# LayerNorm epsilon folded into the bn_aggr input, last-key bias moved to the Scalar engine, and the set-up and rest-split work reordered across engines

A Trainium2 kernel in raw Bass, reviewed for correctness before it was run.

## The reference

~~~python
import numpy as np
import jax
import jax.numpy as jnp
def _softmax(x, axis=-1):
    return jax.nn.softmax(x, axis=axis)
def _gelu(x):
    return jax.nn.gelu(x, approximate=True)
def _silu(x):
    return jax.nn.silu(x)
def _sigmoid(x):
    return jax.nn.sigmoid(x)
def _layernorm(x, axis=-1, eps=1e-05):
    m = jnp.mean(x, axis=axis, keepdims=True)
    v = jnp.var(x, axis=axis, keepdims=True)
    return (x - m) / jnp.sqrt(v + eps)
def _scatter_add(tgt, idx, src, axis=0):
    return tgt.at[idx].add(src)
def _segment_sum(src, seg, n):
    return jax.ops.segment_sum(src, seg, n)
kernel_name = 'mk_xattn_seq_d1_seqx_r2_5eebc4'
def setup_inputs(seed: int=0):
    np.random.seed(seed)
    _w = jnp.asarray
    def _rec_inputs():
        import jax
        import jax.numpy as jnp
        _rk = jax.random.key(seed)
        x = -0.0009896 + 1 * jax.random.normal(jax.random.fold_in(_rk, 1), (2, 2048, 512), jnp.float32)
        _lenS = 2048 - jax.random.randint(jax.random.fold_in(_rk, 7), (2,), 0, max(1, 2048 // 4) + 1, jnp.int32)
        _lenS2 = 77 - jax.random.randint(jax.random.fold_in(_rk, 8), (2,), 0, max(1, 77 // 4) + 1, jnp.int32)
        _ctx_768P = jax.random.normal(jax.random.fold_in(_rk, 11), (2, 16, 384), jnp.float32)
        _ctx_768c = jax.random.dirichlet(jax.random.fold_in(_rk, 511), 0.3 * jnp.ones((16,), jnp.float32), (2, 77))
        _ctx_768t = jnp.einsum('bsk,bkd->bsd', _ctx_768c, _ctx_768P)
        _ctx_768t = _ctx_768t * jax.lax.rsqrt(jnp.mean(jnp.square(_ctx_768t)) + 1e-12) * 0.953939
        ctx_768 = 0.00095986 + 0.999812 * (_ctx_768t + 0.3 * jax.random.normal(jax.random.fold_in(_rk, 611), (2, 77, 384), jnp.float32))
        _validS = jnp.arange(2048)[None, :] < _lenS[:, None]
        _validS2 = jnp.arange(77)[None, :] < _lenS2[:, None]
        _causal = jnp.tril(jnp.ones((2048, 2048), dtype=bool))
        mask_BxS2_if1 = jnp.where(jnp.ones((2, 77), dtype=bool), 1, 0).astype(jnp.int32)
        return (x, ctx_768, mask_BxS2_if1)
    x, ctx_768, mask_BxS2_if1 = _rec_inputs()
    def _L0_xattn_setup():
        import jax, jax.numpy as jnp
        import numpy as np
        import math
        H = 8
        D = 512
        D_I = 512
        D_L = 384
        EPS = 1e-05
        key = jax.random.key(seed)
        ks = jax.random.split(key, 8)
        B, NQ, NK = (8, 196, 128)
        img_embed = jax.random.normal(ks[0], (B, NQ, D_I), dtype=jnp.float32)
        sent_embed = jax.random.normal(ks[1], (B, NK, D_L), dtype=jnp.float32)
        atten_mask = jnp.ones((B, NK), dtype=jnp.int32)
        Wq = jax.random.normal(ks[2], (D_I, H * D), dtype=jnp.float32) * (1.0 / math.sqrt(D_I))
        Wk = jax.random.normal(ks[3], (D_L, H * D), dtype=jnp.float32) * (1.0 / math.sqrt(D_L))
        Wv = jax.random.normal(ks[4], (D_L, H * D), dtype=jnp.float32) * (1.0 / math.sqrt(D_L))
        Wo = jax.random.normal(ks[5], (H * D, D_I), dtype=jnp.float32) * (1.0 / math.sqrt(H * D))
        gamma = jnp.ones((D_I,), dtype=jnp.float32)
        beta = jnp.zeros((D_I,), dtype=jnp.float32)
        return {'img_embed': img_embed, 'sent_embed': sent_embed, 'atten_mask': atten_mask, 'Wq': Wq, 'Wk': Wk, 'Wv': Wv, 'Wo': Wo, 'gamma': gamma, 'beta': beta}
    _L0_xattn_all = _L0_xattn_setup()
    _L0_xattn_in = {k: v for k, v in _L0_xattn_all.items() if k in ('Wq', 'Wk', 'Wv', 'Wo', 'gamma', 'beta')}
    del _L0_xattn_all
    return {'x': x, 'ctx_768': ctx_768, 'mask_BxS2_if1': mask_BxS2_if1, 'L0_xattn_Wq': _L0_xattn_in['Wq'], 'L0_xattn_Wk': _L0_xattn_in['Wk'], 'L0_xattn_Wv': _L0_xattn_in['Wv'], 'L0_xattn_Wo': _L0_xattn_in['Wo'], 'L0_xattn_gamma': _L0_xattn_in['gamma'], 'L0_xattn_beta': _L0_xattn_in['beta']}
def reference(x, ctx_768, mask_BxS2_if1, L0_xattn_Wq, L0_xattn_Wk, L0_xattn_Wv, L0_xattn_Wo, L0_xattn_gamma, L0_xattn_beta):
    import jax
    import jax.numpy as jnp
    def _L0_xattn_ref(img_embed, sent_embed, atten_mask, Wq, Wk, Wv, Wo, gamma, beta):
        import jax, jax.numpy as jnp
        import numpy as np
        import math
        H = 8
        D = 512
        D_I = 512
        D_L = 384
        EPS = 1e-05
        B = img_embed.shape[0]
        Q = (img_embed @ Wq).reshape(B, -1, H, D).transpose(0, 2, 1, 3)
        K = (sent_embed @ Wk).reshape(B, -1, H, D).transpose(0, 2, 1, 3)
        V = (sent_embed @ Wv).reshape(B, -1, H, D).transpose(0, 2, 1, 3)
        score = jnp.einsum('bhqd,bhkd->bhqk', Q, K) / math.sqrt(D)
        mask = (atten_mask != 0)[:, None, None, :]
        score = jnp.where(mask, score, -jnp.inf)
        attn = jax.nn.softmax(score, axis=-1)
        ctx = jnp.einsum('bhqk,bhkd->bqhd', attn, V).reshape(B, -1, H * D)
        out = ctx @ Wo + img_embed
        mu = jnp.mean(out, axis=-1, keepdims=True)
        var = jnp.var(out, axis=-1, keepdims=True)
        return (out - mu) * jax.lax.rsqrt(var + EPS) * gamma + beta
    x = _L0_xattn_ref(x, ctx_768, mask_BxS2_if1, L0_xattn_Wq, L0_xattn_Wk, L0_xattn_Wv, L0_xattn_Wo, L0_xattn_gamma, L0_xattn_beta)
    return x
_drawn_inputs = setup_inputs
def setup_inputs(seed=0):
    import zlib
    import numpy as np
    out = dict(_drawn_inputs(seed))
    spreads = {'L0_xattn_gamma': (1.0, 0.2), 'L0_xattn_beta': (0.0, 0.1)}
    factors = {}
    for name, (base, spread) in spreads.items():
        noise = np.random.default_rng([zlib.crc32(name.encode()), seed]).standard_normal(out[name].shape)
        drawn = base * np.exp(spread * noise) if base else spread * noise
        out[name] = jnp.asarray(drawn.astype(out[name].dtype))
    for name, factor in factors.items():
        out[name] = (out[name] * factor).astype(out[name].dtype)
    return out
~~~

## The kernel before

This version passed the check below.

Parts that the change does not touch are left out, as marked.

~~~python
from contextlib import ExitStack
import concourse.bass as bass
from concourse import mybir
F32 = mybir.dt.float32
F32R = mybir.dt.float32r
I32 = mybir.dt.int32
ALU = mybir.AluOpType
ACT = mybir.ActivationFunctionType
AX_X = mybir.AxisListType.X
P = 128
BANK = 512
EPS = 1e-5
DMA_INC = 16
HALF_LOWEST = -3.0e38
PAD_FROM = 96
STRIP = 32
class Shapes:
    def __init__(self, x_tiles, ctx_t, w_proj, w_out, mask):
        self.tiles = x_tiles.shape[0]
        self.model_t = x_tiles.shape[2]
        self.model = self.model_t * P
        self.ctx_t = ctx_t.shape[1]
# ... lines 23 to 44 left out
def build(nc, x_tiles, x_rows, ctx_t, wk, wq_t, wv, wo, mask, gamma, beta, out):
    s = Shapes(x_tiles, ctx_t, wk, wo, mask)
    T, H, USES = s.tiles, s.heads, 2 * s.heads
    W_RING, XT_RING, X_RING, OUT_RING = 3, 2, 3, 3
    CHUNK = 2
    CHUNKS = T // CHUNK
    WARM_UP = 8
    FREE_VW = 3
    FULL_PROJ, FULL_OUT = 3, 2
    RESTS_OF_VECTOR = (USES - 1,)
    STRIPS = P // STRIP
    NPAIRS = T // 2
    A11, A12, A22, S1, S2, S3, S4 = range(7)
    T1, T2, T4, T3 = range(4)
    PRODUCTS, SPLITS, COMBINED = 7, 4, 5
    KT = s.model_t // 2
    T_ORDER = (T1, T3, T2, T4)
    T_STEPS = {T1: 3, T3: 5, T2: 6, T4: 8}
    T_PARTS = [(n, b) for b in range(s.batches) for n in T_ORDER]
    t_no = {part: n + 1 for n, part in enumerate(T_PARTS)}
    assert CHUNK == 2 and s.per_batch % 2 == 0
    with ExitStack() as stack:
        def sb(name, shape, dt=F32):
            return stack.enter_context(nc.sbuf_tensor(name, shape, dt))
        def sem(name):
            return stack.enter_context(nc.semaphore(name))
        ctx_sb = sb("ctx_sb", [P, s.ctx_t, s.toks])
        with ExitStack() as early:
            ctx_rel = early.enter_context(nc.sbuf_tensor("ctx_rel", [P, s.ctx_t, s.kept_toks], F32))
            rel_split = early.enter_context(nc.sbuf_tensor("rel_split", [P, s.ctx_t, 2 * s.kept_toks], F32R))
# ... lines 75 to 85 left out
        with ExitStack() as late:
            def lt(name, shape, dt=F32):
                return late.enter_context(nc.sbuf_tensor(name, shape, dt))
# ... lines 89 to 98 left out
        with ExitStack() as raw:
            w_proj_sb = [raw.enter_context(nc.sbuf_tensor(f"w_proj{n}", [P, s.dim_t, s.ctx_t, P], F32))
                         for n in range(W_RING)]
            w_out_sb = [raw.enter_context(nc.sbuf_tensor(f"w_out{n}", [P, s.model_t, s.dim_t, P], F32))
# ... lines 103 to 106 left out
        with ExitStack() as spare:
            mask_bias = spare.enter_context(nc.sbuf_tensor("mask_bias", [P, s.batches, s.half], F32))
# ... lines 109 to 115 left out
        def vw_and_proj(name, n):
            with ExitStack() as early:
                early.enter_context(nc.sbuf_tensor(f"vw_first{n}", [P, FREE_VW, s.batches, s.model], F32R))
                w_proj_hi.append(early.enter_context(nc.sbuf_tensor(f"w_proj_hi{n}", [P, s.dim_t, s.ctx_t, P], F32R)))
            with ExitStack() as early:
                early.enter_context(nc.sbuf_tensor(f"vw_taken{n}", [P, FREE_VW, s.batches, s.model], F32R))
                if n == 0:
                    t_sb.extend(early.enter_context(nc.sbuf_tensor(f"t_sb{b}", [P, KT, s.kept_half], F32))
                                for b in range(s.batches + 1))
                else:
                    wo_lo_odd.append(early.enter_context(nc.sbuf_tensor("wo_lo_odd", [P, s.model_t, s.dim_t, P], F32R)))
# ... lines 127 to 129 left out
        with ExitStack() as spare:
            first_keys = spare.enter_context(nc.sbuf_tensor("first_keys", [P, s.dim_t, s.toks], F32))
# ... lines 132 to 139 left out
        with ExitStack() as early:
            strip_sb = [early.enter_context(nc.sbuf_tensor(f"strip_sb{n}", [P, s.model], F32)) for n in range(2)]
        c12 = sb("c12", [P, s.half])
        prob_rest = [sb(f"prob_rest{n}", [P, s.rest_rows]) for n in range(2)]
        sb("gap2", [P, 288 - 2 * s.rest_rows])
        prob1 = sb("prob1", [P, s.row])
        neg_max = [sb(f"neg_max{n}", [P, H]) for n in range(2)]
        sums = [sb(f"sums{n}", [P, H]) for n in range(2)]
        inv_sums = sb("inv_sums", [P, H])
        stats = sb("stats", [P, 1, 6])
        mean_var = [sb(f"mean_var{n}", [P, 2]) for n in range(2)]
        var_eps0 = sb("var_eps0", [P, 1])
        rstd0 = sb("rstd0", [P, 1])
        with ExitStack() as early:
            def et(name, shape, dt=F32):
                return early.enter_context(nc.sbuf_tensor(name, shape, dt))
            w_out_hi = [et("w_out_hi0", [P, s.model_t, s.dim_t, P], F32R), w_out_hi1]
            with ExitStack() as parts:
                second_keys = parts.enter_context(nc.sbuf_tensor("second_keys", [P, s.kept_row], F32))
# ... lines 159 to 171 left out
                   second_keys[:, :].rearrange("p (m k) -> p m k", m=s.dim_t)]
        pt_hi = [sb(f"pt_hi{n}", [P, s.key_t, P], F32R) for n in range(2)]
        pt_lo = [sb(f"pt_lo{n}", [P, s.key_t, P], F32R) for n in range(2)]
        sb("gap5", [P, s.model])
        centred = [sb(f"centred{n}", [P, s.model]) for n in range(2)]
        out_sb = [sb(f"out_sb{n}", [P, s.model]) for n in range(OUT_RING)]
        var_eps = [var_eps0, sb("var_eps1", [P, 1])]
        rstd = [rstd0, sb("rstd1", [P, 1])]
        stats_last = sb("stats_last", [P, 2, 6])
        pairs = [stack.enter_context(nc.psum_tensor(f"pair{n}", [P, 2, 512], F32)) for n in range(4)]
        ps_scores = pairs[1::-1]
        bank_a, bank_b = ps_scores[0][:, 0, :], ps_scores[0][:, 1, :]
        bank_d, bank_e = ps_scores[1][:, 0, :], ps_scores[1][:, 1, :]
        ps_pt = pairs[2]
        pt_blocks = ps_pt[:, :, :].rearrange("p a n -> p (a n)")[:, 0:s.key_t * P]\
# ... lines 187 to 190 left out
        HALF_HEADS = s.heads // 2
# ... lines 192 to 214 left out
        act_exp_a, act_seed, pe_open = sem("act_exp_a"), sem("act_seed"), sem("pe_open")
        dve_mask, dve_ctx_lo, dve_o_lo = sem("dve_mask"), sem("dve_ctx_lo"), sem("dve_o_lo")
        dve_kv_lo, dve_rest = sem("dve_kv_lo"), sem("dve_rest")
        dve_a_lo, dve_vw_lo = sem("dve_a_lo"), sem("dve_vw_lo")
        dve_max, dve_inv, dve_prob = sem("dve_max"), sem("dve_inv"), sem("dve_prob")
        dve_pt_lo, dve_resid, dve_stats, dve_mv = sem("dve_pt_lo"), sem("dve_resid"), sem("dve_stats"), sem("dve_mv")
        dve_ve, dve_rows, dve_t, dve_t_lo = sem("dve_ve"), sem("dve_rows"), sem("dve_t"), sem("dve_t_lo")
        dve_comb, dve_half_max = sem("dve_comb"), sem("dve_half_max")
        dve_rel, dve_first_keys, dve_last_key = sem("dve_rel"), sem("dve_first_keys"), sem("dve_last_key")
        dve_centred, dve_pad, dve_last = sem("dve_centred"), sem("dve_pad"), sem("dve_last")
        pool_const, pool_p_lo = sem("pool_const"), sem("pool_p_lo")
        pool_rstd, pool_out = sem("pool_rstd"), sem("pool_out")
        pool_sum, pool_xo_lo = sem("pool_sum"), sem("pool_xo_lo")
        pool_o_lo, pool_v_rest, pool_turned = sem("pool_o_lo"), sem("pool_v_rest"), sem("pool_turned")
        LAST = T - 1
        COLS = s.model // 2
        last_ab = ps_scores[0][:, :, 0:COLS]
        def halves_of(t):
            return t.rearrange("p (a n) -> p a n", a=2)
# ... lines 234 to 253 left out
        def kept_of(t):
            return t.rearrange("p (h k) -> p h k", k=s.keys)[:, :, 0:s.kept]
        def last_of(t):
            return t.rearrange("p (h k) -> p h k", k=s.keys)[:, :, s.kept]
        def by_batch(ap):
# ... lines 259 to 284 left out
        def by_vector(u):
            return u < H or u in RESTS_OF_VECTOR
        def values(u, k, low):
            at = low * s.toks + s.rest
            return kv_t[u % 2][:, k, at:at + P]
        def ends_of(rows, count):
            return bass.AP(rows.tensor, rows.offset,
                           [*rows.ap[:-1], [2 * s.keys, count], [2 * s.keys - s.rest, 2], [1, s.rest]])
        def rest_values(u, low):
            return ends_of(kv_t[u % 2][:, :, low * s.toks:(low + 1) * s.toks], 1)[:, :, 0, :, :].bitcast(F32)
        def mains_of(t):
# ... lines 296 to 326 left out
        def t_sum(n, b):
            return {T1: t_sb[2 * b][:, :, :], T3: sum_w, T2: sum_z, T4: t_sb[2 * b][:, :, :]}[n]
        t_steps = [right_steps(b) for b in range(s.batches)]
        def steps_of(n):
            at = T_ORDER.index(n)
            return range(T_STEPS[T_ORDER[at - 1]] if at else 0, T_STEPS[n])
        def t_done(n, b):
            ahead = [part for part in T_PARTS if t_no[part] <= t_no[n, b]]
            return sum(len(steps_of(m)) for m, _ in ahead)
        def batch_of(p):
            return 2 * p // s.per_batch
        kv_scale = [float(s.dim) ** -0.5] * H + [1.0] * H
        block = stack.enter_context(nc.Block())
        @block.sync
        def _(sp):
            xt_v = x_tiles.rearrange("t p k q -> p t (k q)")
            x_v = x_rows.rearrange("(t p) n -> p t n", p=P)
            def load_xt(c):
                if c < XT_RING:
                    sp.wait_ge(dve_first_keys, 2)
                else:
                    sp.wait_ge(act_xo_hi, SPLITS * (c - XT_RING + 1))
# ... lines 349 to 425 left out
        def _(pe):
# ... lines 427 to 444 left out
            def project_full(u):
                for m in range(s.dim_t):
                    half = m // 2
                    if u == 1 and m == 0:
                        pe.wait_ge(dve_rel, 1)
                    if u == H + 1 and m == 0:
                        pe.wait_ge(pool_turned, 2)
# ... lines 452 to 471 left out
            def out_product_full(u):
                if u == 0:
                    pe.wait_ge(dve_first_keys, 2)
                else:
                    wait_kv(u, 1)
# ... lines 477 to 542 left out
            def open_bank_a():
                taken = HALF_HEADS * s.slot
                pe.wait_ge(act_t_hi, len(T_PARTS))
                pe.wait_ge(dve_t_lo, len(T_PARTS))
                pe.matmul(bank_a[:, 0:taken], ones[:, 0:P], ones[:, 0:taken], start=True, stop=True)\
                  .then_inc(pe_open, 1)
# ... lines 549 to 606 left out
            def last_out_rows():
                b = LAST // s.per_batch
                pe.wait_ge(dve_pt_lo, LAST + 1)
                pe.wait_ge(act_x, 1)
                hi, lo = pt_hi[LAST % 2], pt_lo[LAST % 2]
# ... lines 612 to 669 left out
        def _(act):
# ... lines 671 to 674 left out
            def round_rel():
                act.wait_ge(dve_rel, 1)
                act.activation(rel_split[:, :, 0:s.kept_toks], ctx_rel[:, :, :], ACT.Copy).then_inc(act_ctx_hi, 1)
            def round_w_proj(u):
                act.wait_ge(ld_w_proj[u % W_RING], use_w_proj(u))
                if u >= FULL_PROJ + 2:
                    act.wait_ge(pe_proj, 2 * (u - 1))
                for half in range(2):
                    act.activation(half_cols(w_proj_hi[u % 2], half), half_cols(w_proj_sb[u % W_RING], half),
                                   ACT.Copy).then_inc(act_p_hi, 1)
            def round_w_out(u):
                act.wait_ge(ld_w_out[u % W_RING], use_w_out(u))
                if u > FULL_OUT:
                    act.wait_ge(pe_outp, 2 * (u - 1))
                for half in range(2):
                    act.activation(half_cols(w_out_hi[u % 2], half), half_cols(w_out_sb[u % W_RING], half),
                                   ACT.Copy).then_inc(act_o_hi, 1)
            def round_kv(u):
                if u >= 2:
# ... lines 694 to 696 left out
                for half in range(2):
                    act.wait_ge(pe_proj, 2 * u + half + 1)
                    act.activation(to[:, 2 * half:2 * half + 2, 0:toks], whole_proj(u, half),
                                   ACT.Copy, scale=kv_scale[u]).then_inc(act_kv_hi, 1)
            def take_out_product(u, half):
                act.wait_ge(pe_outp, 2 * u + half + 1)
                act.activation(head_cols(a_hi, half, u), by_batch(first(ps_outp[half], u)), ACT.Copy).then_inc(act_a_hi, 1)
            def split_vw(h):
                act.wait_ge(pe_outp, main_done(h))
                if h == 0:
                    act.wait_ge(pe_proj, 2 * H)
                elif h // 2 == FREE_VW:
                    act.wait_ge(dve_t_lo, t_no[T4, 0])
                    act.wait_ge(dve_t, t_done(T2, 1))
                for n in range(2):
                    act.activation(vw_half(vw_hi, h, n), ps_vw[n * s.main:(n + 1) * s.main, :], ACT.Copy)\
                       .then_inc(act_vw_hi, 1)
            def take_strips(h):
# ... lines 715 to 717 left out
                for g in range(STRIPS):
                    e = act.activation(strip_sb[h % 2][0:s.rest_toks, g * P:(g + 1) * P],
                                       ps_strips[g * STRIP:g * STRIP + s.rest_toks, :], ACT.Copy)
                e.then_inc(act_strip, 1)
            def split_rest(b):
                if b == 0:
                    for n in range(2):
                        act.wait_ge(ld_rest[n], DMA_INC * s.batches * (H // 2))
                    act.wait_ge(dve_pad, 2)
                act.activation(vw_hi[0:s.rest_rows, s.key_t - 1, b, :], rest_rows[0:s.rest_rows, b, :], ACT.Copy)\
                   .then_inc(act_vw_hi, 1)
            def seed(p):
                if p == 0:
                    act.wait_ge(pe_open, 1)
                    act.wait_ge(dve_rows, s.batches)
                else:
                    act.wait_ge(act_exp_a, p)
                act.activation(scores_a, mask_bias[:, batch_of(p), :].rearrange("p (h k) -> p h k", k=s.keys),
                               ACT.Copy).then_inc(act_seed, 1)
            def exps_first(p):
                i = 2 * p
# ... lines 739 to 758 left out
            def round_t(n, b):
                act.wait_ge(dve_t, t_done(n, b))
                act.activation(t_at(t_hi, a_hi, n, b), t_sum(n, b), ACT.Copy).then_inc(act_t_hi, 1)
            def round_blocks(p):
                c = p
# ... lines 764 to 770 left out
                act.activation(xo_hi[p % 2][:, A11:A12 + 1, :, :],
                               xt_in[c % XT_RING][:, 0, :].rearrange("p (b k q) -> p b k q", b=2, q=P),
                               ACT.Copy).then_inc(act_xo_hi, 1)
                act.activation(xo_hi[p % 2][:, A22, :, :], block_of(c, 1, 1), ACT.Copy).then_inc(act_xo_hi, 1)
            def round_sums(p):
                act.wait_ge(pool_sum, 4 * p + 2)
                act.activation(xo_hi[p % 2][:, S1:S2 + 1, :, :], x_sum[:, 0:2, :, :], ACT.Copy).then_inc(act_xo_hi, 1)
                act.wait_ge(pool_sum, 4 * p + 4)
                act.activation(xo_hi[p % 2][:, S3:S4 + 1, :, :], x_sum[:, 2:4, :, :], ACT.Copy).then_inc(act_xo_hi, 1)
            def copy_s1(p):
                act.wait_ge(pe_prod, PRODUCTS * p + 1)
                if p > 0:
                    act.wait_ge(dve_comb, COMBINED * (p - 1) + 1)
                act.activation(kept_heads(s1[:, :]), kept_a, ACT.Copy).then_inc(act_s1, 1)
            def split_pt(i):
                act.wait_ge(pe_pt, i + 1)
                if i >= 2:
                    act.wait_ge(pe_out, i - 1)
                act.activation(pt_hi[i % 2][:, :, :], pt_blocks, ACT.Copy).then_inc(act_pt_hi, 1)
            def scale(i):
                c = centred[i % 2][:, :]
                act.wait_ge(pool_rstd, i + 1)
                act.wait_ge(dve_centred, i + 1)
                act.activation(c, c, ACT.Copy, scale=rstd[i % 2][:, 0:1]).then_inc(act_scaled, 1)
            def scale_first_half(i):
                c = centred[i % 2][:, 0:COLS]
                act.wait_ge(pool_rstd, i + 1)
                act.wait_ge(dve_centred, i + 1)
                act.activation(c, c, ACT.Copy, scale=rstd[i % 2][:, 0:1]).then_inc(act_scaled, 1)
            def last_x():
                c = LAST // CHUNK
                act.wait_ge(ld_x[c % X_RING], use(c, X_RING))
                act.wait_ge(act_exp_a, NPAIRS)
                act.wait_ge(dve_comb, COMBINED * NPAIRS)
                act.activation(last_ab, halves_of(x_in[c % X_RING][:, LAST % CHUNK, :]), ACT.Copy).then_inc(act_x, 1)
            round_rel()
            round_kv(0)
            for u in range(USES):
# ... lines 809 to 839 left out
                elif u == H + 2:
                    round_t(T4, 0)
                elif u == H + 3:
                    round_t(T1, 1)
                elif u == H + 4:
                    round_t(T2, 1)
                elif u == H + 5:
                    round_t(T4, 1)
            copy_s1(0)
            split_rest(0)
            round_sums(1)
            exps_first(0)
            copy_s1(1)
            exps_second(0)
            split_pt(0)
            round_blocks(2)
            round_sums(2)
            exps_first(1)
            split_pt(1)
            split_rest(1)
            exps_second(1)
            for p in range(2, NPAIRS):
                a = 2 * p
                copy_s1(p)
                split_pt(a - 2)
                if p > 2:
                    scale(a - 4)
                if p + 1 < NPAIRS:
                    round_blocks(p + 1)
                    round_sums(p + 1)
                if p == 2:
                    scale(0)
                split_pt(a - 1)
                exps_first(p)
                scale(a - 3)
                exps_second(p)
            split_pt(T - 2)
            last_x()
            scale(T - 4)
            split_pt(T - 1)
            scale(T - 3)
            scale_first_half(T - 2)
            act.wait_ge(dve_last, 3)
            act.dma_start(out[LAST * P:T * P, COLS:s.model], out_sb[LAST % OUT_RING][:, COLS:s.model])\
               .then_inc(stored_last, DMA_INC)
        @block.vector
        def _(dve):
            def relate_ctx():
                dve.wait_ge(ld_ctx, DMA_INC)
                for b in range(s.batches):
                    keys = ctx_sb[:, :, b * s.keys:(b + 1) * s.keys]
                    base = keys[:, :, s.kept:s.keys].to_broadcast([P, s.ctx_t, s.kept])
                    mm = dve.tensor_tensor(ctx_rel[:, :, b * s.kept:(b + 1) * s.kept], keys[:, :, 0:s.kept], base,
                                           ALU.subtract)
                mm.then_inc(dve_rel, 1)
            def split_rel():
                dve.wait_ge(act_ctx_hi, 1)
                dve.tensor_tensor(rel_split[:, :, s.kept_toks:2 * s.kept_toks], ctx_rel[:, :, :],
                                  rel_split[:, :, 0:s.kept_toks].bitcast(F32), ALU.subtract).then_inc(dve_ctx_lo, 1)
            def relate_first_keys():
                for half in range(2):
# ... lines 901 to 904 left out
                    dve.tensor_tensor(by_batch(kv_full[0][:, tiles, :]), keys[:, :, :, 0:s.kept], base, ALU.subtract)\
                       .then_inc(dve_first_keys, 1)
            def bias_of_mask():
                dve.wait_ge(ld_mask, DMA_INC)
                dve.tensor_scalar(mask_low[:, :], mask_sb[:, :], 0.0, HALF_LOWEST, ALU.is_equal, ALU.mult)\
                   .then_inc(dve_mask, 1)
            def split_w_out(u):
                to = w_out_lo[u % W_RING] if u < H else values_lo(u)
# ... lines 913 to 953 left out
            def split_vw(h):
                for n in range(2):
                    dve.wait_ge(act_vw_hi, 2 * h + n + 1)
                    dve.tensor_tensor(vw_half(vw_lo, h, n), ps_vw[n * s.main:(n + 1) * s.main, :],
                                      vw_half(vw_hi, h, n).bitcast(F32), ALU.subtract).then_inc(dve_vw_lo, 1)
            def split_rest(b):
                dve.wait_ge(act_vw_hi, 2 * H + b + 1)
                dve.tensor_tensor(vw_lo[0:s.rest_rows, s.key_t - 1, b, :], rest_rows[0:s.rest_rows, b, :],
                                  vw_hi[0:s.rest_rows, s.key_t - 1, b, :].bitcast(F32), ALU.subtract)\
                   .then_inc(dve_vw_lo, 1)
            def clear_pad(v):
                dve.wait_ge(pe_proj, 2 * H)
                if v is vw_hi:
                    dve.wait_ge(dve_t_lo, len(T_PARTS))
                dve.memset(v[PAD_FROM:P, s.key_t - 1, :, :].bitcast(F32), 0.0).then_inc(dve_pad, 1)
            def bias_rows():
                dve.wait_ge(dve_mask, 1)
                for b in range(s.batches):
                    low = mask_low[:, b * s.keys:(b + 1) * s.keys].unsqueeze(1).to_broadcast([P, H // 2, s.keys])
                    dve.tensor_tensor(mask_bias[:, b, :].rearrange("p (h k) -> p h k", h=H // 2), low, low, ALU.add)\
                       .then_inc(dve_rows, 1)
            def right_sum(b, first, last):
                for k in range(first, last):
                    if k == 0:
                        dve.wait_ge(dve_a_lo, 2 * H)
                    if k == 0 and b > 0:
                        dve.wait_ge(dve_t_lo, t_no[T2, b - 1])
                    elif k == T_STEPS[T2]:
                        dve.wait_ge(dve_t_lo, t_no[T2, b])
                    if b or k:
                        dve.wait_ge(dve_t, b * T_STEPS[T4] + k)
                    to, x, y, op = t_steps[b][k]
                    dve.tensor_tensor(to, x, y, op).then_inc(dve_t, 1)
            def split_t(n, b):
                dve.wait_ge(act_t_hi, t_no[n, b])
                dve.tensor_tensor(t_at(t_lo, a_lo, n, b), t_sum(n, b),
                                  t_at(t_hi, a_hi, n, b).bitcast(F32), ALU.subtract).then_inc(dve_t_lo, 1)
            def combine_first(p):
                add_u2(p)
                add_w2(p)
            def add_u2(p):
                dve.wait_ge(pe_prod, PRODUCTS * p + 2)
                dve.wait_ge(act_s1, p + 1)
                if p > 0:
                    dve.wait_ge(dve_comb, COMBINED * p)
                dve.tensor_tensor(u2, bank_b[:, 0:s.kept_half], s1[:, :], ALU.add).then_inc(dve_comb, 1)
            def add_w2(p):
                dve.wait_ge(pe_prod, PRODUCTS * p + 3)
                dve.wait_ge(dve_comb, COMBINED * p + 1)
                dve.tensor_tensor(w2, bank_d[:, 0:s.kept_half], u2, ALU.add).then_inc(dve_comb, 1)
            def new_batch(p):
                return 2 * p % s.per_batch == 0
            def last_key_bias(p, heads):
                at = batch_of(p) * s.keys + s.kept
                return mask_low[:, at:at + 1].to_broadcast([P, heads])
            def combine_c22(p):
                dve.wait_ge(pe_prod, s3_done(p))
                dve.wait_ge(dve_comb, COMBINED * p + 2)
                if p > 0:
                    dve.wait_ge(act_exp, 2 * p)
                if new_batch(p):
                    low = last_key_bias(p, H)
                    dve.tensor_tensor(last_of(c2[:, :]), low, low, ALU.add).then_inc(dve_last_key, 1)
                dve.tensor_tensor(kept_of(c2[:, s.half:s.row]), kept_heads(bank_b[:, 0:s.kept_half]), kept_heads(w2),
                                  ALU.add).then_inc(dve_comb, 1)
            def max_of(to, src):
                return dve.tensor_reduce(to, src, AX_X, ALU.max, negate=True)
            def by_keys(t):
                return t.rearrange("p (h k) -> p h k", k=s.keys)
            def max_c11(p):
                a = 2 * p
                dve.wait_ge(pe_prod, c11_done(p))
                if p > 0:
                    dve.wait_ge(act_exp, a - 1)
                max_of(neg_max[a % 2][:, 0:HALF_HEADS], scores_a).then_inc(dve_half_max, 1)
            def combine_c12(p):
                a = 2 * p
                dve.wait_ge(pe_prod, PRODUCTS * p + 6)
                if p == 0:
                    dve.wait_ge(ld_rest[0], DMA_INC * s.batches * (H // 2))
                if new_batch(p):
                    low = last_key_bias(p, HALF_HEADS)
                    dve.tensor_tensor(last_of(c12[:, :]), low, low, ALU.add).then_inc(dve_last_key, 1)
                dve.tensor_tensor(kept_of(c12[:, :]), kept_heads(bank_d[:, 0:s.kept_half]), kept_heads(w2), ALU.add)\
                   .then_inc(dve_comb, 1)
                dve.wait_ge(dve_comb, COMBINED * p + 4)
                dve.wait_ge(dve_last_key, 2 * (batch_of(p) + 1))
                max_of(neg_max[a % 2][:, HALF_HEADS:H], by_keys(c12[:, :])).then_inc(dve_max, 1)
            def combine_c21(p):
                a = 2 * p
                dve.wait_ge(pe_prod, PRODUCTS * p + 7)
                dve.tensor_tensor(kept_of(c2[:, 0:s.half]), kept_heads(bank_b[:, 0:s.kept_half]), kept_heads(u2),
                                  ALU.add).then_inc(dve_comb, 1)
                dve.wait_ge(dve_comb, COMBINED * p + 5)
                dve.wait_ge(act_exp, a)
                max_of(neg_max[(a + 1) % 2][:, :], by_keys(c2[:, :])).then_inc(dve_max, 1)
            def normalise(i):
                inv = bank_e[:, 0:H]
                dve.wait_ge(act_exp, i + 1)
                if i > 0:
                    dve.wait_ge(dve_prob, i)
                dve.reciprocal(inv, sums[i % 2][:, :]).then_inc(dve_inv, 1)
# ... lines 1056 to 1068 left out
            def residual(i):
# ... lines 1070 to 1075 left out
                y = ps_out[:, i % 2, 0:s.model]
                dve.tensor_tensor(y, ps_out[:, i % 2, 0:s.model], x_in[c % X_RING][:, i % CHUNK, :], ALU.add)\
                   .then_inc(dve_resid, 1)
            def layer_norm(i):
                moments(i)
                centre(i, ps_out[:, i % 2, 0:s.model])
            def moments(i):
                y = ps_out[:, i % 2, 0:s.model]
                dve.wait_ge(dve_resid, i + 1)
                dve.bn_stats(stats[:, 0, :], y).then_inc(dve_stats, 1)
                dve.wait_ge(dve_stats, i + 1)
                mv = mean_var[i % 2]
                dve.bn_aggr(mv[:, :], stats[:, 0, :]).then_inc(dve_mv, 1)
                add_eps(i)
            def add_eps(i):
                mv = mean_var[i % 2]
                dve.wait_ge(dve_mv, i + 1)
                if i >= 2:
                    dve.wait_ge(pool_rstd, i - 1)
                dve.tensor_scalar(var_eps[i % 2][:, :], mv[:, 1:2], EPS, None, ALU.add).then_inc(dve_ve, 1)
            def centre(i, y):
                mv = mean_var[i % 2]
                if i == 0:
                    dve.wait_ge(dve_vw_lo, 2 * H + s.batches)
                if i >= 2:
                    dve.wait_ge(pool_out, i - 1)
                dve.scalar_tensor_tensor(out=centred[i % 2][:, :], in0=y, scalar=mv[:, 0:1], in1=gamma_sb[:, :],
                                         op0=ALU.subtract, op1=ALU.mult).then_inc(dve_centred, 1)
            def finish(i, cols):
                last = i % OUT_RING
                dve.wait_ge(pool_rstd, i + 1)
                dve.wait_ge(dve_centred, i + 1)
                dve.wait_ge(stored[last], DMA_INC * (i // OUT_RING))
                dve.scalar_tensor_tensor(out=out_sb[last][:, cols], in0=centred[i % 2][:, cols],
                                         scalar=rstd[i % 2][:, 0:1], in1=beta_sb[:, cols], op0=ALU.mult,
                                         op1=ALU.add).then_inc(dve_last, 1)
            def last_moments(half):
                dve.wait_ge(pe_last, half + 1)
                dve.bn_stats(stats_last[:, half, :], last_ab[:, half, :]).then_inc(dve_stats, 1)
            def last_centre():
                mv = mean_var[LAST % 2]
                dve.wait_ge(dve_stats, LAST + 2)
                dve.bn_aggr(mv[:, :], stats_last[:, :, :]).then_inc(dve_mv, 1)
                add_eps(LAST)
                dve.wait_ge(pool_out, LAST - 1)
                dve.scalar_tensor_tensor(out=halves_of(centred[LAST % 2][:, :]), in0=last_ab, scalar=mv[:, 0:1],
                                         in1=halves_of(gamma_sb[:, :]), op0=ALU.subtract, op1=ALU.mult)\
                   .then_inc(dve_centred, 1)
            relate_ctx()
            split_rel()
            relate_first_keys()
            bias_of_mask()
            for u in range(USES):
                if H <= u < USES - 1 and by_vector(u + 1):
                    split_w_out(u + 1)
                if u + 1 < USES and not whole_out(u + 1):
# ... lines 1132 to 1147 left out
                elif u == H + 3:
                    split_t(T4, 0)
                    right_sum(1, 2, 4)
                elif u == H + 4:
                    right_sum(1, 5, 6)
                    split_t(T1, 1)
                elif u == H + 5:
                    split_t(T2, 1)
                    right_sum(1, 6, 8)
                elif u == H + 6:
                    split_t(T4, 1)
                split_vw(u - H)
                if u == H:
                    right_sum(0, 3, 5)
                elif u == H + 2:
                    right_sum(1, 0, 2)
                elif u == H + 3:
                    right_sum(1, 4, 5)
                elif u == H + 4:
                    split_t(T3, 1)
                elif u == H + 5:
                    clear_pad(vw_lo)
                    bias_rows()
                elif u == H + 6:
                    clear_pad(vw_hi)
            combine_first(0)
            max_c11(0)
            combine_c22(0)
            combine_c12(0)
            combine_c21(0)
            split_rest(0)
            normalise(0)
            combine_first(1)
            max_c11(1)
            combine_c22(1)
            split_pt(0)
            normalise(1)
            combine_c12(1)
            combine_c21(1)
            normalise(2)
            residual(0)
            split_pt(1)
            moments(0)
            for p in range(2, NPAIRS):
                a = 2 * p
                if p == 2:
                    normalise(a - 1)
                    combine_first(p)
                    split_pt(a - 2)
                    split_rest(1)
                    centre(0, ps_out[:, 0, 0:s.model])
                else:
                    combine_first(p)
                    normalise(a - 1)
                    split_pt(a - 2)
                residual(a - 3)
# ... lines 1204 to 1226 left out
            finish(LAST, slice(0, COLS))
            finish(LAST, slice(COLS, s.model))
        @block.gpsimd
        def _(pool):
            pool.memset(minus_half[:, :], -0.5)
            pool.memset(identity[:, :], 0.0).then_inc(pool_const, 1)
            pool.wait_ge(pool_const, 1)
            pool.affine_select(out=identity[:, :], in_=identity[:, :], compare_op=ALU.not_equal, fill=1.0, base=0,
                               pattern=[[-1, P]], channel_multiplier=1).then_inc(pool_const, 1)
            pool.wait_ge(pool_const, 2)
            def inverse_deviation(i):
                pool.wait_ge(dve_ve, i + 1)
                if i >= 2:
                    pool.wait_ge(act_scaled, i - 1)
                pool.tensor_tensor(rstd[i % 2][:, :], var_eps[i % 2][:, :], minus_half[:, :], ALU.pow).then_inc(pool_rstd, 1)
            def shift(i):
                pool.wait_ge(act_scaled, i + 1)
                if i >= OUT_RING:
                    pool.wait_ge(stored[i % OUT_RING], DMA_INC * (i // OUT_RING))
                pool.tensor_tensor(out_sb[i % OUT_RING][:, :], centred[i % 2][:, :], beta_sb[:, :], ALU.add)\
                    .then_inc(pool_out, 1)
            def shift_first_half(i):
                pool.wait_ge(act_scaled, i + 1)
                pool.wait_ge(stored[i % OUT_RING], DMA_INC * (i // OUT_RING))
                pool.tensor_tensor(out_sb[i % OUT_RING][:, 0:COLS], centred[i % 2][:, 0:COLS], beta_sb[:, 0:COLS],
                                   ALU.add).then_inc(pool_out, 1)
            def block_sums(p):
                c = p
# ... lines 1255 to 1260 left out
                else:
                    pool.wait_ge(act_xo_hi, SPLITS * p)
                    pool.wait_ge(pool_xo_lo, SPLITS * p)
                pool.tensor_tensor(sum1, a21, a22, ALU.add).then_inc(pool_sum, 1)
                pool.wait_ge(pool_sum, 4 * p + 1)
                pool.tensor_tensor(sum2, sum1, a11, ALU.subtract).then_inc(pool_sum, 1)
# ... lines 1267 to 1291 left out
            for b in range(s.batches):
                pool.tensor_copy(ctx_turned[:, :, (1 - b) * s.keys:(2 - b) * s.keys],
                                 ctx_sb[:, :, b * s.keys:(b + 1) * s.keys]).then_inc(pool_turned, 1)
            for u in (v for v in range(USES) if not whole(v)):
                for half in range(2):
# ... lines 1297 to 1345 left out
def kernel(x, ctx_768, mask_BxS2_if1, L0_xattn_Wq, L0_xattn_Wk, L0_xattn_Wv, L0_xattn_Wo, L0_xattn_gamma,
# ... lines 1347 to 1378 left out
    aps = {n: nc.dram_tensor(n, a.shape, mybir.dt.from_np(a.dtype), kind="ExternalInput").ap()
           for n, a in arrays.items()}
    out = nc.dram_tensor("out", (batches * queries, model), F32, kind="ExternalOutput").ap()
# ... lines 1382 to 1385 left out
~~~

## The change

The Vector engine is to do less on the critical path. Epsilon becomes a third statistics group (count 0, mean 0, `s.model * EPS`) that `bn_aggr` adds to the variance, which removes the separate add and its buffers. The constant last-key columns of `c12` and `c2` are written by the Scalar engine once per batch. `split_t(T4, 1)` moves forward so that the score bank opens sooner, the pad clears and mask rows are moved around it, and `split_rest(1)` runs before the steady loop.

~~~diff
--- before.py
+++ after.py
@@ -145,11 +145,10 @@
         prob1 = sb("prob1", [P, s.row])
         neg_max = [sb(f"neg_max{n}", [P, H]) for n in range(2)]
         sums = [sb(f"sums{n}", [P, H]) for n in range(2)]
         inv_sums = sb("inv_sums", [P, H])
-        stats = sb("stats", [P, 1, 6])
+        stats = sb("stats", [P, 15])
         mean_var = [sb(f"mean_var{n}", [P, 2]) for n in range(2)]
-        var_eps0 = sb("var_eps0", [P, 1])
         rstd0 = sb("rstd0", [P, 1])
         with ExitStack() as early:
             def et(name, shape, dt=F32):
                 return early.enter_context(nc.sbuf_tensor(name, shape, dt))
@@ -174,11 +173,9 @@
         pt_lo = [sb(f"pt_lo{n}", [P, s.key_t, P], F32R) for n in range(2)]
         sb("gap5", [P, s.model])
         centred = [sb(f"centred{n}", [P, s.model]) for n in range(2)]
         out_sb = [sb(f"out_sb{n}", [P, s.model]) for n in range(OUT_RING)]
-        var_eps = [var_eps0, sb("var_eps1", [P, 1])]
         rstd = [rstd0, sb("rstd1", [P, 1])]
-        stats_last = sb("stats_last", [P, 2, 6])
         pairs = [stack.enter_context(nc.psum_tensor(f"pair{n}", [P, 2, 512], F32)) for n in range(4)]
         ps_scores = pairs[1::-1]
         bank_a, bank_b = ps_scores[0][:, 0, :], ps_scores[0][:, 1, :]
         bank_d, bank_e = ps_scores[1][:, 0, :], ps_scores[1][:, 1, :]
@@ -217,11 +214,11 @@
         dve_kv_lo, dve_rest = sem("dve_kv_lo"), sem("dve_rest")
         dve_a_lo, dve_vw_lo = sem("dve_a_lo"), sem("dve_vw_lo")
         dve_max, dve_inv, dve_prob = sem("dve_max"), sem("dve_inv"), sem("dve_prob")
         dve_pt_lo, dve_resid, dve_stats, dve_mv = sem("dve_pt_lo"), sem("dve_resid"), sem("dve_stats"), sem("dve_mv")
-        dve_ve, dve_rows, dve_t, dve_t_lo = sem("dve_ve"), sem("dve_rows"), sem("dve_t"), sem("dve_t_lo")
+        pool_eps, dve_rows, dve_t, dve_t_lo = sem("pool_eps"), sem("dve_rows"), sem("dve_t"), sem("dve_t_lo")
         dve_comb, dve_half_max = sem("dve_comb"), sem("dve_half_max")
-        dve_rel, dve_first_keys, dve_last_key = sem("dve_rel"), sem("dve_first_keys"), sem("dve_last_key")
+        dve_rel, dve_first_keys, act_last_key = sem("dve_rel"), sem("dve_first_keys"), sem("act_last_key")
         dve_centred, dve_pad, dve_last = sem("dve_centred"), sem("dve_pad"), sem("dve_last")
         pool_const, pool_p_lo = sem("pool_const"), sem("pool_p_lo")
         pool_rstd, pool_out = sem("pool_rstd"), sem("pool_out")
         pool_sum, pool_xo_lo = sem("pool_sum"), sem("pool_xo_lo")
@@ -334,8 +331,10 @@
             ahead = [part for part in T_PARTS if t_no[part] <= t_no[n, b]]
             return sum(len(steps_of(m)) for m, _ in ahead)
         def batch_of(p):
             return 2 * p // s.per_batch
+        def new_batch(p):
+            return 2 * p % s.per_batch == 0
         kv_scale = [float(s.dim) ** -0.5] * H + [1.0] * H
         block = stack.enter_context(nc.Block())
         @block.sync
         def _(sp):
@@ -725,8 +724,15 @@
                         act.wait_ge(ld_rest[n], DMA_INC * s.batches * (H // 2))
                     act.wait_ge(dve_pad, 2)
                 act.activation(vw_hi[0:s.rest_rows, s.key_t - 1, b, :], rest_rows[0:s.rest_rows, b, :], ACT.Copy)\
                    .then_inc(act_vw_hi, 1)
+            def last_keys(p):
+                act.wait_ge(dve_mask, 1)
+                at = batch_of(p) * s.keys + s.kept
+                for scores in (c12, c2):
+                    heads = last_of(scores[:, :])
+                    act.activation(heads, mask_low[:, at:at + 1].to_broadcast([P, heads.shape[1]]), ACT.Copy, scale=2.0)\
+                       .then_inc(act_last_key, 1)
             def seed(p):
                 if p == 0:
                     act.wait_ge(pe_open, 1)
                     act.wait_ge(dve_rows, s.batches)
@@ -846,18 +852,19 @@
                 elif u == H + 5:
                     round_t(T4, 1)
             copy_s1(0)
             split_rest(0)
+            last_keys(0)
             round_sums(1)
             exps_first(0)
             copy_s1(1)
             exps_second(0)
             split_pt(0)
+            split_rest(1)
             round_blocks(2)
             round_sums(2)
             exps_first(1)
             split_pt(1)
-            split_rest(1)
             exps_second(1)
             for p in range(2, NPAIRS):
                 a = 2 * p
                 copy_s1(p)
@@ -872,8 +879,10 @@
                 split_pt(a - 1)
                 exps_first(p)
                 scale(a - 3)
                 exps_second(p)
+                if p + 1 < NPAIRS and new_batch(p + 1):
+                    last_keys(p + 1)
             split_pt(T - 2)
             last_x()
             scale(T - 4)
             split_pt(T - 1)
@@ -1000,21 +1009,13 @@
             def add_w2(p):
                 dve.wait_ge(pe_prod, PRODUCTS * p + 3)
                 dve.wait_ge(dve_comb, COMBINED * p + 1)
                 dve.tensor_tensor(w2, bank_d[:, 0:s.kept_half], u2, ALU.add).then_inc(dve_comb, 1)
-            def new_batch(p):
-                return 2 * p % s.per_batch == 0
-            def last_key_bias(p, heads):
-                at = batch_of(p) * s.keys + s.kept
-                return mask_low[:, at:at + 1].to_broadcast([P, heads])
             def combine_c22(p):
                 dve.wait_ge(pe_prod, s3_done(p))
                 dve.wait_ge(dve_comb, COMBINED * p + 2)
                 if p > 0:
                     dve.wait_ge(act_exp, 2 * p)
-                if new_batch(p):
-                    low = last_key_bias(p, H)
-                    dve.tensor_tensor(last_of(c2[:, :]), low, low, ALU.add).then_inc(dve_last_key, 1)
                 dve.tensor_tensor(kept_of(c2[:, s.half:s.row]), kept_heads(bank_b[:, 0:s.kept_half]), kept_heads(w2),
                                   ALU.add).then_inc(dve_comb, 1)
             def max_of(to, src):
                 return dve.tensor_reduce(to, src, AX_X, ALU.max, negate=True)
@@ -1030,23 +1031,21 @@
                 a = 2 * p
                 dve.wait_ge(pe_prod, PRODUCTS * p + 6)
                 if p == 0:
                     dve.wait_ge(ld_rest[0], DMA_INC * s.batches * (H // 2))
-                if new_batch(p):
-                    low = last_key_bias(p, HALF_HEADS)
-                    dve.tensor_tensor(last_of(c12[:, :]), low, low, ALU.add).then_inc(dve_last_key, 1)
                 dve.tensor_tensor(kept_of(c12[:, :]), kept_heads(bank_d[:, 0:s.kept_half]), kept_heads(w2), ALU.add)\
                    .then_inc(dve_comb, 1)
                 dve.wait_ge(dve_comb, COMBINED * p + 4)
-                dve.wait_ge(dve_last_key, 2 * (batch_of(p) + 1))
+                dve.wait_ge(act_last_key, 2 * (batch_of(p) + 1))
                 max_of(neg_max[a % 2][:, HALF_HEADS:H], by_keys(c12[:, :])).then_inc(dve_max, 1)
             def combine_c21(p):
                 a = 2 * p
                 dve.wait_ge(pe_prod, PRODUCTS * p + 7)
                 dve.tensor_tensor(kept_of(c2[:, 0:s.half]), kept_heads(bank_b[:, 0:s.kept_half]), kept_heads(u2),
                                   ALU.add).then_inc(dve_comb, 1)
                 dve.wait_ge(dve_comb, COMBINED * p + 5)
                 dve.wait_ge(act_exp, a)
+                dve.wait_ge(act_last_key, 2 * (batch_of(p) + 1))
                 max_of(neg_max[(a + 1) % 2][:, :], by_keys(c2[:, :])).then_inc(dve_max, 1)
             def normalise(i):
                 inv = bank_e[:, 0:H]
                 dve.wait_ge(act_exp, i + 1)
@@ -1081,21 +1080,20 @@
                 centre(i, ps_out[:, i % 2, 0:s.model])
             def moments(i):
                 y = ps_out[:, i % 2, 0:s.model]
                 dve.wait_ge(dve_resid, i + 1)
-                dve.bn_stats(stats[:, 0, :], y).then_inc(dve_stats, 1)
+                if i == 0:
+                    dve.wait_ge(pool_eps, 1)
+                dve.bn_stats(stats[:, 6:12], y).then_inc(dve_stats, 1)
                 dve.wait_ge(dve_stats, i + 1)
-                mv = mean_var[i % 2]
-                dve.bn_aggr(mv[:, :], stats[:, 0, :]).then_inc(dve_mv, 1)
-                add_eps(i)
-            def add_eps(i):
+                aggregate(i, stats[:, 6:15])
+            def aggregate(i, parts):
+                if i >= 2:
+                    dve.wait_ge(pool_rstd, i - 1)
+                dve.bn_aggr(mean_var[i % 2][:, :], parts).then_inc(dve_mv, 1)
+            def centre(i, y):
                 mv = mean_var[i % 2]
                 dve.wait_ge(dve_mv, i + 1)
-                if i >= 2:
-                    dve.wait_ge(pool_rstd, i - 1)
-                dve.tensor_scalar(var_eps[i % 2][:, :], mv[:, 1:2], EPS, None, ALU.add).then_inc(dve_ve, 1)
-            def centre(i, y):
-                mv = mean_var[i % 2]
                 if i == 0:
                     dve.wait_ge(dve_vw_lo, 2 * H + s.batches)
                 if i >= 2:
                     dve.wait_ge(pool_out, i - 1)
@@ -1110,14 +1108,14 @@
                                          scalar=rstd[i % 2][:, 0:1], in1=beta_sb[:, cols], op0=ALU.mult,
                                          op1=ALU.add).then_inc(dve_last, 1)
             def last_moments(half):
                 dve.wait_ge(pe_last, half + 1)
-                dve.bn_stats(stats_last[:, half, :], last_ab[:, half, :]).then_inc(dve_stats, 1)
+                dve.bn_stats(stats[:, 6 * half:6 * half + 6], last_ab[:, half, :]).then_inc(dve_stats, 1)
             def last_centre():
                 mv = mean_var[LAST % 2]
                 dve.wait_ge(dve_stats, LAST + 2)
-                dve.bn_aggr(mv[:, :], stats_last[:, :, :]).then_inc(dve_mv, 1)
-                add_eps(LAST)
+                aggregate(LAST, stats[:, :])
+                dve.wait_ge(dve_mv, LAST + 1)
                 dve.wait_ge(pool_out, LAST - 1)
                 dve.scalar_tensor_tensor(out=halves_of(centred[LAST % 2][:, :]), in0=last_ab, scalar=mv[:, 0:1],
                                          in1=halves_of(gamma_sb[:, :]), op0=ALU.subtract, op1=ALU.mult)\
                    .then_inc(dve_centred, 1)
@@ -1153,10 +1151,8 @@
                     split_t(T1, 1)
                 elif u == H + 5:
                     split_t(T2, 1)
                     right_sum(1, 6, 8)
-                elif u == H + 6:
-                    split_t(T4, 1)
                 split_vw(u - H)
                 if u == H:
                     right_sum(0, 3, 5)
                 elif u == H + 2:
@@ -1164,12 +1160,13 @@
                 elif u == H + 3:
                     right_sum(1, 4, 5)
                 elif u == H + 4:
                     split_t(T3, 1)
+                    clear_pad(vw_lo)
                 elif u == H + 5:
-                    clear_pad(vw_lo)
+                    split_t(T4, 1)
+                elif u == H + 6:
                     bias_rows()
-                elif u == H + 6:
                     clear_pad(vw_hi)
             combine_first(0)
             max_c11(0)
             combine_c22(0)
@@ -1183,8 +1180,9 @@
             split_pt(0)
             normalise(1)
             combine_c12(1)
             combine_c21(1)
+            split_rest(1)
             normalise(2)
             residual(0)
             split_pt(1)
             moments(0)
@@ -1193,9 +1191,8 @@
                 if p == 2:
                     normalise(a - 1)
                     combine_first(p)
                     split_pt(a - 2)
-                    split_rest(1)
                     centre(0, ps_out[:, 0, 0:s.model])
                 else:
                     combine_first(p)
                     normalise(a - 1)
@@ -1233,13 +1230,15 @@
             pool.wait_ge(pool_const, 1)
             pool.affine_select(out=identity[:, :], in_=identity[:, :], compare_op=ALU.not_equal, fill=1.0, base=0,
                                pattern=[[-1, P]], channel_multiplier=1).then_inc(pool_const, 1)
             pool.wait_ge(pool_const, 2)
+            pool.memset(stats[:, 12:14], 0.0)
+            pool.memset(stats[:, 14:15], s.model * EPS).then_inc(pool_eps, 1)
             def inverse_deviation(i):
-                pool.wait_ge(dve_ve, i + 1)
+                pool.wait_ge(dve_mv, i + 1)
                 if i >= 2:
                     pool.wait_ge(act_scaled, i - 1)
-                pool.tensor_tensor(rstd[i % 2][:, :], var_eps[i % 2][:, :], minus_half[:, :], ALU.pow).then_inc(pool_rstd, 1)
+                pool.tensor_tensor(rstd[i % 2][:, :], mean_var[i % 2][:, 1:2], minus_half[:, :], ALU.pow).then_inc(pool_rstd, 1)
             def shift(i):
                 pool.wait_ge(act_scaled, i + 1)
                 if i >= OUT_RING:
                     pool.wait_ge(stored[i % OUT_RING], DMA_INC * (i // OUT_RING))
~~~

## The check

The check is the build for the chip, then a run in the instruction-level simulator with its race detector on. The run must end, and the outputs must be finite and agree with the reference within bounds. The ways it can end:

A. it passes
B. a data race: two accesses to the same memory (SBUF, PSUM or DRAM) that nothing orders, a PSUM bank conflict among them
C. a semaphore race: a wait that different increments can meet, or an increment or clear that is not ordered with a wait and can change what the wait sees
D. deadlock or hang: instructions wait on each other for ever, whether the build finds the cycle, the simulator stops, or the run times out
E. NaN or inf turns up in an output or on the way
F. wrong values: finite, but they differ from the reference by more than the check allows
G. a read of memory that was never written or still holds another tile's data, or an access out of bounds
H. the build refuses the kernel: no space, an operand or instruction that the hardware rules do not allow, or a check of the builder such as low-precision accumulation
I. the chip stops the program with an error

## The review, before the run

**Reordered set-up on Vector (least trusted).** `clear_pad(vw_lo)` moves from the end of trip H+5 to the end of trip H+4.
- It zeroes partitions 96–127 of tile 4 of `vw_lo`. Its only explicit wait is `pe_proj >= 2 * H`, which frees `w_proj_hi1`.
- `vw_and_proj` puts a second tenant there. `wo_lo_odd` is `[P, model_t, dim_t, P]` = 4·4·128 = 2048 floats, placed after `FREE_VW` = 3 tiles of 2·512. It fills tiles 3 and 4 exactly.
- It overlaps `w_proj_hi1`, so it can only serve value uses u >= 8. The name suggests the low half of Wo for odd u.
- Use 15 cannot live there, because `split_vw(6)` writes tile 3 after Vector has run `split_w_out(15)`. That leaves 9, 11 and probably 13.
- Old place: `split_vw(5)` waits `act_vw_hi` 12. Scalar raises that only after `pe_outp` reaches `main_done(5)`, so the product of use 13 was finished.
- New place: Vector has only waited `act_vw_hi` 10, so only use 12 is known to be done. GpSimd may be writing the low half for use 13, and TensorE has yet to read it. Nothing visible orders the memset with either.
- `values_lo` is hidden, so use 13 living there is an inference. The old position was the first safe one under that reading.

**T4 and `bias_rows`.** `split_t(T4, 1)` now waits `act_t_hi` 8 inside trip H+5. Scalar's `round_t(T4, 1)` needs `dve_t` 16, which `right_sum(1, 6, 8)` supplies earlier in that trip. The order of `dve_t_lo` increments (T1, T3, T2, T4) is kept. `bias_rows` now follows `split_vw(6)`. It would deadlock only if the hidden `seed(0)` stood before Scalar's `split_vw(6)`, which is unlikely.

**Last-key columns.**
- `c12` lies over `strip_sb0`. `last_keys(0)` follows `split_rest(0)`, which waits for both `ld_rest` semaphores, so the strip DMAs have finished reading.
- `act_last_key` gets 2 per batch, and both maxima wait `2 * (batch_of(p) + 1)`: 2, then 4 from p = 8.
- `last_keys(8)` follows `exps_second(7)`. Those exps need Vector's maxima, so the old columns have been read.
- The kept and last columns are disjoint elements, and `2 * mask_low` equals the old `low + low`.
- The hidden home of `c2` should be free by then. Scalar has passed `pe_prod` 1, `dve_pad` 2 and all the strips.

**Statistics.**
- 6:15 is three triples and 0:15 is five. Counts total 512, so the added term is 512·1e-5/512 = EPS. A count of 0 is harmless if the aggregate divides by the total only; 9 elements must be legal as a multiple of three.
- Columns 12:15 are written by GpSimd at the start. `moments(0)` waits `pool_eps` 1. The unsignalled memset of 12:14 precedes the signalled one on the same engine.
- That early write would be harmful if `stats` lay under a set-up tensor. `strip_sb` ends 4096 bytes from its base, and `stats` starts near 5008. The raw weight rings cannot reach it, since live `vw` tiles lie between.
- `last_moments(1)` reuses 6:12 after the earlier aggregates, the last of which `centre(LAST - 1)` has waited for with `dve_mv >= LAST`. `dve_stats` still reaches LAST+2.

**mean_var.** GpSimd reads column 1 after `dve_mv >= i + 1`. The next writer of the slot waits `pool_rstd >= i - 1`. `centre` waits `dve_mv`. These are safe, and `rstd` is unchanged.

**split_rest(1).** Both halves move earlier together. Vector waits `act_vw_hi` 2H+2, which Scalar gives after `split_pt(0)`. There is no cycle, and `centre(0)` still waits for `dve_vw_lo` 2H+2.

**Space.** With 32-byte slots, 64+64+32 replaces 32+64+32+32, so the layout does not move. Packed tightly it moves by 32 bytes.

Chances: A 0.37, B 0.47, C 0.01, D 0.04, E 0.02, F 0.03, G 0.01, H 0.05, I 0.00.

Forecast: B

## The result

The version failed with a data race.

~~~text
RaceCondition: Single-core race (core 0)
WRITE(c12) without proper synchronization with prior op READ(c12) which is Activation instruction #347, but this WRITE is only synchronized with Activation instructions through #345.
Prior Instruction I-3500 : ACT Activation wait:S[dve_max]>=15 out=[dt.float32@prob0_set+308:[[616, 128], [1, 77]], dt.float32@sums0_set+4:[[8, 128], [1, 1]]] in=[dt.float32@c12_set:[[308, 128], [1, 77]], dt.float32@neg_max0_set+4:[[8, 128], [1, 1]], 1, 0] func=ActivationFunctionType.Exp 
Current Instruction I-3517 : ACT Activation wait:S[dve_mask]>=1 out=[dt.float32@c12_set+76:[[308, 128], [77, 4]]] in=[dt.float32@mask_low_set+153:[[154, 128], [0, 4]], 0, 2, 0] func=ActivationFunctionType.Copy  update:S[act_last_key]++1
~~~

## The repair

A later version passed the same check. Against the failing version:

~~~diff
--- before.py
+++ after.py
@@ -721,18 +721,20 @@
             def split_rest(b):
                 if b == 0:
                     for n in range(2):
                         act.wait_ge(ld_rest[n], DMA_INC * s.batches * (H // 2))
                     act.wait_ge(dve_pad, 2)
                 act.activation(vw_hi[0:s.rest_rows, s.key_t - 1, b, :], rest_rows[0:s.rest_rows, b, :], ACT.Copy)\
                    .then_inc(act_vw_hi, 1)
             def last_keys(p):
                 act.wait_ge(dve_mask, 1)
+                if p > 0:
+                    act.wait_ge(act_exp, 2 * p)
                 at = batch_of(p) * s.keys + s.kept
                 for scores in (c12, c2):
                     heads = last_of(scores[:, :])
                     act.activation(heads, mask_low[:, at:at + 1].to_broadcast([P, heads.shape[1]]), ACT.Copy, scale=2.0)\
                        .then_inc(act_last_key, 1)
             def seed(p):
                 if p == 0:
                     act.wait_ge(pe_open, 1)
                     act.wait_ge(dve_rows, s.batches)
~~~

## Why

**The fault.** The race is between two instructions of the Scalar engine. The first is an Exp that reads `c12`. The second is the new Copy in `last_keys` that overwrites its last-key column. No semaphore wait orders the completion of the first before the start of the second.

**Which instances.** The input has 2 · 2048 rows, so there are 32 tiles, 16 pairs and 16 tiles per batch. `new_batch(p)` is true for p = 0 and p = 8. `if p + 1 < NPAIRS and new_batch(p + 1):` therefore fires once, at the end of trip p = 7, and calls `last_keys(8)`.

The message agrees. The Copy reads `mask_low_set+153`, and `at` for batch 1 is 77 + 76 = 153. It writes `c12_set+76`, step 77, four times, which is the last key of each of the four heads in `c12`.

The earlier read waits for `dve_max` 15. `dve_max` rises twice per pair, first from `combine_c12`, so 15 is the `c12` maximum of pair 7. The Exp writes `prob0` from element 308 = 4 · 77, which is head 4 of tile 14. It reads elements 0 to 76 of `c12`, and element 76 is the first one the Copy overwrites.

**Where the order was lost.** Before the change, Vector wrote both columns.
- `combine_c22(p)` first did `dve.wait_ge(act_exp, 2 * p)`, then wrote the `c2` column.
- `combine_c12(p)` wrote the `c12` column later on the same engine.
- `act_exp` rises once per tile, since `normalise(i)` waits for `i + 1`. At p = 8 the wait was for 16, so every Exp of tiles 14 and 15 had completed.

The change moved the writes to Scalar. The moved code has only `act.wait_ge(dve_mask, 1)`, satisfied long before. The `act_exp` wait stayed behind on Vector, where it no longer covers these writes.

The visible Vector waits do not supply the order indirectly. `combine_c21(7)` waits for `act_exp` 14 before its maximum, so by these waits `dve_max` 16 proves the Exps only through tile 13. What Scalar has left is its own program order, which the detector does not accept as completion.

`last_keys(0)` has no earlier Exp of these buffers. The `c2` write after `exps_second(7)` has the same shape and comes after the `c12` write. The tool stopped at `c12`, so a separate report for `c2` was not run.

**The repair.** `if p > 0:` with `act.wait_ge(act_exp, 2 * p)` makes Scalar wait for 16 before either Copy. That covers the `c12` reads of tile 14 and the `c2` reads of tile 15, and it is the bound the old code had.

It cures the fault, because it is a true wait on completion. It cannot hang: the increments come from Exps that stand earlier in Scalar's own stream. The condition `p > 0` only skips a wait for 0.

Nothing else differs between the failing and the passing version. The epsilon triple in `stats`, the early `clear_pad(vw_lo)`, the moved `split_t(T4, 1)` and `bias_rows`, and the earlier `split_rest(1)` are all still there, so they did not cause the failure.

**Not settled.** The message says the write is synchronized through instruction #345. Which wait gives that bound, and how #345 and #347 are numbered, cannot be counted from the printed lines.

## On a chip

Harm on a chip looks unlikely for the reported pair, because the PSUM page of the Trainium skill calls the ScalarE queue strict FIFO and the code puts `scale(11)` and the whole of `exps_second(7)` between the read and the write. The `c2` write follows its last read more closely, with at least the `c12` Copy between, and the skill reports back-to-back ACTIVATEs overlapping by about 93 ns. No skill page measures a same-engine write after read on ScalarE, so nothing shown proves it harmless.

## The review in hindsight

The letter was right and the place was wrong. The review rested its forecast on `clear_pad(vw_lo)`, which the repair leaves untouched in a version that passes.

It looked at the real site and closed it: "`last_keys(8)` follows `exps_second(7)`. Those exps need Vector's maxima, so the old columns have been read." The maxima settle only Vector's reads. The Exps read the same columns, and for them the step assumed that earlier in Scalar's stream means finished.

The printed code argued against that assumption. `seed(p)` does `act.wait_ge(act_exp_a, p)` before Scalar overwrites scores whose Exps it issued itself, and Vector repeatedly waits on its own `dve_comb`. The old writers stood behind `dve.wait_ge(act_exp, 2 * p)` in `combine_c22`. Asking which wait protected the removed `dve.tensor_tensor(last_of(c12[:, :]), low, low, ALU.add)`, and whether `last_keys` had its equal, would have found the fault before any run.

## What to carry to other kernels

When a write moves to another engine, list every wait that stood ahead of it on the old engine, those in earlier functions included, and carry over each one that guards the buffer. If the new engine is itself the last reader, the hazard remains: the race detector asks for a wait or an explicit drain that proves the read complete, such as a wait on that engine's own completion semaphore, not just program order. Check the write also at the trip where the buffer is used again, here p = 8, since at p = 0 no Exp has yet read the buffer and this fault cannot show.
